# A change to a kernel

A Trainium2 kernel in Tile for eight cores. Each change is traced through the code before it is run; then its result is given, and at the end why.

## The inputs

From the reference program:

~~~python
kernel_name = 'mk_sandwich_d1_jaxref_r8_128839'
~~~

The reference program's inputs, by name, type and shape, before any split over the cores:

~~~text
L0_attn_x: bfloat16 [4, 256, 256]
L0_attn_wq: bfloat16 [256, 16, 128]
L0_attn_wk: bfloat16 [256, 16, 128]
L0_attn_wv: bfloat16 [256, 16, 128]
L0_attn_wo: bfloat16 [16, 128, 256]
L0_ffn_router_weight: bfloat16 [16, 256]
L0_ffn_router_bias: bfloat16 [16]
L0_ffn_gate_up_proj: bfloat16 [16, 256, 512]
L0_ffn_gate_up_proj_bias: bfloat16 [16, 512]
L0_ffn_down_proj: bfloat16 [16, 256, 256]
L0_ffn_down_proj_bias: bfloat16 [16, 256]
~~~

## The kernel

This version passes the check below.

~~~python
import math
import ml_dtypes
import numpy as np
import concourse.dve_ops as dve_ops
from concourse import bass, mybir
from concourse.kernels.custom_comms.operand import DstId, remote_transfer
from concourse.masks import make_identity
from concourse.replica_groups import (
    PhysicalAddress,
    get_dma_mask_from_physical,
    logical_to_physical_core_id,
)
A = mybir.AluOpType
F = mybir.ActivationFunctionType
AX = mybir.AxisListType
BF = mybir.dt.bfloat16
F32 = mybir.dt.float32
EPS = 1e-5
ALPHA = 1.702
SILU_CAP = ALPHA * 7.0 / (1.0 + math.exp(-ALPHA * 7.0))
CORES = [list(range(8))]
def input_shard_spec():
    return {
        "L0_attn_x": (("core_a", "core_b"), None, None),
        "L0_attn_wq": (None, "hbm", None),
        "L0_attn_wk": (None, "hbm", None),
        "L0_attn_wv": (None, "hbm", None),
        "L0_attn_wo": ("hbm", None, None),
    }
def _pair_writes(arm):
    node = arm.node_id_4 & 1
    first = arm.logical - arm.logical % 8
    me = arm.logical % 8
    taken, writes = 0, []
    for g in range(2):
        pd = logical_to_physical_core_id((first + (me & ~1) + g) % 128, node, trn_type="TRN2")
        free = get_dma_mask_from_physical(arm.pa.phys, pd) & ~taken
        engines = [e for e in range(16) if free >> e & 1][:8]
        mask = sum(1 << e for e in engines)
        taken |= mask
        pa = PhysicalAddress.from_phys(pd)
        writes.append((g, DstId(rid=arm.pa.rid, pnc=pa.pnc), mask, len(engines)))
    return me & 1, writes
def kernel(tc, ins, outs):
    nc = tc.nc
    pe, act, dve, pool, sp = nc.tensor, nc.scalar, nc.vector, nc.gpsimd, nc.sync
    x_in = ins["L0_attn_x"]
    out = outs[0]
    pos = np.arange(256, dtype=np.float32)[None, :]
    fr = (10000.0 ** (-np.arange(64, dtype=np.float32) / 64.0)).astype(np.float32)
    rad = np.tile(fr[:, None] * pos, (2, 1))
    cos_t = np.cos(rad)
    sin_t = np.stack([np.sin(rad), -np.sin(rad)], axis=1)
    tables = np.concatenate([cos_t, sin_t.reshape(128, 512)], axis=1).astype(ml_dtypes.bfloat16)
    rope_d = nc.inline_tensor(tables, name="rope_tables")
    sb = tc.sbuf_pool(name="sb", bufs=1)
    wk2 = tc.sbuf_pool(name="wk2", bufs=2)
    ps = tc.psum_pool(name="ps", bufs=1)
    with sb as sb, wk2 as w2, ps as ps:
        def mm_psum(dt=F32, n=512):
            return ps.tile([128, n], dt, name="mm", bufs=3)
        g = sp.partition_id() % 2
        x_sb = sb.tile([128, 2, 256], BF, name="x_sb")
        sp.dma_start(out=x_sb[:], in_=x_in[0].rearrange("(t p) m -> p t m", p=128))
        wq = sb.tile([128, 2, 1024], BF, name="wq")
        wk = sb.tile([128, 2, 1024], BF, name="wk")
        wv = sb.tile([128, 2, 1024], BF, name="wv")
        wo = sb.tile([128, 8, 256], BF, name="wo")
        rope = sb.tile([128, 768], BF, name="rope")
        def wview(n):
            return ins[n].rearrange("(p k) h d -> p k (h d)", k=2)
        for hh in range(2):
            cols = slice(512 * hh, 512 * hh + 512)
            sp.dma_start(out=wq[:, :, cols], in_=wview("L0_attn_wq")[:, :, cols])
            sp.dma_start(out=wk[:, :, cols], in_=wview("L0_attn_wk")[:, :, cols])
        act.dma_start(out=rope[:], in_=rope_d[:])
        sp.dma_start(out=wv[:], in_=wview("L0_attn_wv"))
        sp.dma_start(out=wo[:], in_=ins["L0_attn_wo"].rearrange("h d m -> d h m"))
        x_own = sb.tile([64, 2, 256], BF, name="x_own")
        sp.dma_start(
            out=x_own[:],
            in_=x_in[0].rearrange("(t s p) m -> p s t m", s=2, p=64)[:, bass.ds(g, 1), :, :].rearrange(
                "p s t m -> p (s t) m"
            ),
        )
        rw_sb = sb.tile([16, 256], BF, name="rw_sb")
        rb_sb = sb.tile([1, 16], BF, name="rb_sb")
        gub_sb = sb.tile([16, 512], BF, name="gub_sb")
        db_sb = sb.tile([16, 256], BF, name="db_sb")
        act.dma_start(out=rw_sb[:], in_=ins["L0_ffn_router_weight"][:, :])
        act.dma_start(out=rb_sb[:], in_=ins["L0_ffn_router_bias"][None, :])
        act.dma_start(out=gub_sb[:], in_=ins["L0_ffn_gate_up_proj_bias"][:, :])
        act.dma_start(out=db_sb[:], in_=ins["L0_ffn_down_proj_bias"][:, :])
        gu = sb.tile([128, 16, 2, 512], BF, name="gu")
        dn = sb.tile([128, 16, 2, 256], BF, name="dn")
        for q in range(8):
            es = slice(2 * q, 2 * q + 2)
            sp.dma_start(
                out=gu[:, es], in_=ins["L0_ffn_gate_up_proj"][es].rearrange("e (p k) f -> p e k f", k=2)
            )
            sp.dma_start(
                out=dn[:, es], in_=ins["L0_ffn_down_proj"][es].rearrange("e (p k) h -> p e k h", k=2)
            )
        ident = sb.tile([128, 128], BF, name="ident")
        make_identity(nc, ident[:])
        identf = sb.tile([128, 128], F32, name="identf")
        make_identity(nc, identf[:])
        mask = sb.tile([128, 128], BF, name="mask")
        pool.memset(mask[:], 0.0)
        pool.affine_select(
            out=mask[:], in_=mask[:], compare_op=A.is_ge, fill=-1e30, base=0, pattern=[[-1, 128]], channel_multiplier=1
        )
        halfneg = sb.tile([128, 1], F32, name="halfneg")
        pool.memset(halfneg[:], -0.5)
        ones_r = sb.tile([1, 64], F32, name="ones_r")
        pool.memset(ones_r[:], 1.0)
        rbf = sb.tile([1, 16], F32, name="rbf")
        dve.tensor_copy(rbf[:], rb_sb[:])
        def ln_stats(src, n):
            st = w2.tile([128, 6], F32, name="st", bufs=4)
            mv = w2.tile([128, 4], F32, name="mv", bufs=4)
            dve.bn_stats(st[:n], src)
            dve.bn_aggr(mv[:n, 0:2], st[:n])
            dve.tensor_scalar(mv[:n, 2:3], mv[:n, 1:2], EPS, None, A.add)
            pool.tensor_tensor(mv[:n, 3:4], mv[:n, 2:3], halfneg[:n], A.pow)
            return mv[:n, 0:1], mv[:n, 3:4]
        xn = sb.tile([128, 2, 256], BF, name="xn")
        xT = sb.tile([128, 2, 256], BF, name="xT")
        tp = ps.tile([128, 2, 2, 128], BF, name="pt")
        for t in range(2):
            m, r = ln_stats(x_sb[:, t, :], 128)
            dve.tensor_scalar(xn[:, t, :], x_sb[:, t, :], m, r, A.subtract, A.mult)
            for k in range(2):
                pe.transpose(tp[:, k, t, :], xn[:, t, k::2], ident[:])
        dve.tensor_copy(xT[:].rearrange("p k t -> p (k t)"), tp[:].rearrange("p k t i -> p (k t i)"))
        rwT = sb.tile([128, 2, 16], F32, name="rwT")
        bgT = sb.tile([128, 2, 16], F32, name="bgT")
        buT = sb.tile([128, 16, 2], BF, name="buT")
        tp2 = ps.tile([128, 6, 16], BF, name="pt")
        for k in range(2):
            pe.transpose(tp2[:, k, :], rw_sb[:, k::2], ident[:16, :16])
        for j in range(4):
            pe.transpose(tp2[:, 2 + j, :], gub_sb[:, j::4], ident[:16, :16])
        dve.tensor_copy(rwT[:], tp2[:, 0:2, :])
        dve.tensor_scalar(bgT[:], tp2[:, 2::2, :], ALPHA, None, A.mult)
        dve.tensor_scalar(buT[:].rearrange("p e f -> p f e"), tp2[:, 3::2, :], 1.0, None, A.add)
        qT = sb.tile([128, 4, 2, 256], BF, name="qT")
        kT = sb.tile([128, 4, 2, 256], BF, name="kT")
        for hp in range(4):
            for wt, dst, scale in ((wq, qT, 1.0 / 128.0), (wk, kT, 1.0)):
                p = mm_psum()
                wh = wt[:].rearrange("p k (h two f) -> p k h two f", h=8, two=2)
                for eo in range(2):
                    for k in range(2):
                        for r in range(2):
                            pe.matmul(
                                p[64 * r : 64 * r + 64, eo * 256 : eo * 256 + 256],
                                lhsT=wh[:, k, 2 * hp + r, eo, :],
                                rhs=xT[:, k, :],
                                start=(k == 0),
                                stop=(k == 1),
                            )
                qb = w2.tile([128, 2, 256], BF, name="qb", bufs=3)
                act.activation(qb[:].rearrange("p e t -> p (e t)"), p[:], F.Copy, scale=scale)
                a1 = w2.tile([128, 2, 256], BF, name="a1")
                a2 = w2.tile([128, 2, 256], BF, name="a2")
                dve.tensor_tensor(a1[:], qb[:], rope[:, 0:256].unsqueeze(1).broadcast_to([128, 2, 256]), A.mult)
                pool.tensor_tensor(
                    a2[:], qb[:], rope[:, 256:768].rearrange("p (e t) -> p e t", e=2), A.mult
                )
                for eo in range(2):
                    dve.tensor_tensor(dst[:, hp, eo, :], a1[:, eo, :], a2[:, 1 - eo, :], A.add)
        v_sb = sb.tile([128, 2, 1024], BF, name="v_sb")
        for t in range(2):
            for hh in range(2):
                p = mm_psum()
                for k in range(2):
                    pe.matmul(
                        p[:],
                        lhsT=xT[:, k, t * 128 : t * 128 + 128],
                        rhs=wv[:, k, hh * 512 : hh * 512 + 512],
                        start=(k == 0),
                        stop=(k == 1),
                    )
                act.activation(v_sb[:, t, hh * 512 : hh * 512 + 512], p[:], F.Copy)
        part = [sb.tile([128, 256], F32, name=f"part{t}") for t in range(2)]
        recv = [sb.tile([64, 2, 256], F32, name=f"recv{t}") for t in range(2)]
        last_exp = None
        for t in range(2):
            nk = t + 1
            per = 4 // nk
            oT = w2.tile([128, 8, 128], BF, name="oT")
            groups = 8 // (2 * per)
            for gi in range(groups):
                banks = [ps.tile([128, 512], F32, name=f"s{r}") for r in range(2)]
                for i in range(per):
                    hp = gi * per + i
                    for r in range(2):
                        rows = slice(64 * r, 64 * r + 64)
                        dst = banks[r][:, i * nk * 128 : (i + 1) * nk * 128]
                        for eo in range(2):
                            pe.matmul(
                                dst,
                                lhsT=qT[rows, hp, eo, t * 128 : t * 128 + 128],
                                rhs=kT[rows, hp, eo, 0 : nk * 128],
                                start=(eo == 0),
                                stop=False,
                            )
                    for r in range(2):
                        lo = (i * nk + t) * 128
                        pe.matmul(banks[r][:, lo : lo + 128], lhsT=ident[:], rhs=mask[:], start=False, stop=True)
                nmax = w2.tile([128, 2, 4], F32, name="nmax")
                rsum = w2.tile([128, 2, 4], F32, name="rsum")
                pexp = w2.tile([128, 2, 512], BF, name="pexp")
                for r in range(2):
                    dve.tensor_reduce(
                        nmax[:, r, 0:per],
                        banks[r][:].rearrange("p (i j) -> p i j", i=per),
                        AX.X,
                        A.max,
                        negate=True,
                    )
                for i in range(per):
                    for r in range(2):
                        sl = slice(i * nk * 128, (i + 1) * nk * 128)
                        last_exp = act.activation(
                            pexp[:, r, sl],
                            banks[r][:, sl],
                            F.Exp,
                            bias=nmax[:, r, i : i + 1],
                            accum_out=rsum[:, r, i : i + 1],
                        )
                rinv = w2.tile([128, 2, 4], F32, name="rinv")
                dve.reciprocal(rinv[:, :, 0:per], rsum[:, :, 0:per])
                pn = w2.tile([128, 2, 512], BF, name="pn")
                for i in range(per):
                    for r in range(2):
                        sl = slice(i * nk * 128, (i + 1) * nk * 128)
                        dve.tensor_scalar(pn[:, r, sl], pexp[:, r, sl], rinv[:, r, i : i + 1], None, A.mult)
                ptp = ps.tile([128, 2, 4, 128], BF, name="pt")
                for r in range(2):
                    for b in range(4):
                        pe.transpose(ptp[:, r, b, :], pn[:, r, b * 128 : b * 128 + 128], ident[:])
                pT = w2.tile([128, 2, 4, 128], BF, name="pT")
                dve.tensor_copy(pT[:].rearrange("p a b c -> p (a b c)"), ptp[:].rearrange("p a b c -> p (a b c)"))
                nh = 2 * per
                for half in range(nh // 4):
                    po = ps.tile([128, 4, 128], F32, name="po")
                    for j in range(4):
                        h = gi * nh + half * 4 + j
                        r, i = h % 2, (half * 4 + j) // 2
                        for kt in range(nk):
                            pe.matmul(
                                po[:, j, :],
                                lhsT=v_sb[:, kt, h * 128 : h * 128 + 128],
                                rhs=pT[:, r, i * nk + kt, :],
                                start=(kt == 0),
                                stop=(kt == nk - 1),
                            )
                    h0 = gi * nh + half * 4
                    act.activation(oT[:, h0 : h0 + 4, :], po[:], F.Copy)
            pr = ps.tile([128, 256], F32, name="acc")
            for h in range(8):
                pe.matmul(pr[:], lhsT=oT[:, h, :], rhs=wo[:, h, :], start=(h == 0), stop=(h == 7))
            act.activation(part[t][:], pr[:], F.Copy)
            with tc.collective(
                replica_groups=CORES, shared_outs=[recv[t][:]], sems=1, alternate_barrier_sems=True
            ) as cc:
                total = 0
                for arm in tc.SwitchCoreId([mybir.EngineType.Pool], n=512):
                    me, writes = _pair_writes(arm)
                    cc.remote_dma_fused(
                        [
                            remote_transfer(
                                dst_ids=[dst],
                                dma_engine_mask=m,
                                remote_sem=cc.sems[0].sem,
                                src=part[t][to * 64 : to * 64 + 64, :],
                                dst=recv[t][:, me, :],
                            )
                            for to, dst, m, n in writes
                        ]
                    )
                cc.wait_inc(cc.sems[0], 16, acquire=[recv[t][:]])
        for t in range(2):
            rs = w2.tile([64, 256], F32, name="rs")
            dve.tensor_tensor(rs[:], recv[t][:, 0, :], recv[t][:, 1, :], A.add)
            m, rstd = ln_stats(rs[:], 64)
            z = w2.tile([64, 256], F32, name="z")
            dve.tensor_scalar(z[:], rs[:], m, rstd, A.subtract, A.mult)
            x1 = w2.tile([64, 256], F32, name="x1")
            dve.tensor_tensor(x1[:], z[:], x_own[:, t, :], A.add)
            m, rstd = ln_stats(x1[:], 64)
            xn2 = w2.tile([64, 256], F32, name="xn2")
            dve.tensor_scalar(xn2[:], x1[:], m, rstd, A.subtract, A.mult)
            tpx = ps.tile([128, 2, 64], F32, name="pt")
            for k in range(2):
                pe.transpose(tpx[:, k, :], xn2[:, k::2], identf[:64, :64])
            xT2 = w2.tile([128, 2, 64], BF, name="xT2")
            xT2f = w2.tile([128, 2, 64], F32, name="xT2f")
            act.activation(xT2[:], tpx[:], F.Copy)
            dve.tensor_copy(xT2f[:], tpx[:])
            plg = ps.tile([64, 16], F32, name="acc")
            for k in range(2):
                pe.matmul(plg[:], lhsT=xT2f[:, k, :], rhs=rwT[:, k, :], start=(k == 0), stop=False)
            pe.matmul(plg[:], lhsT=ones_r[:], rhs=rbf[:], start=False, stop=True)
            lg = w2.tile([64, 16], F32, name="lg")
            dve.tensor_copy(lg[:], plg[:])
            top = w2.tile([64, 8], F32, name="top")
            dve.max(top[:], lg[:])
            nb = w2.tile([64, 1], F32, name="nb")
            dve.tensor_scalar(nb[:], top[:, 0:1], -0.5, None, A.mult)
            th = w2.tile([64, 16], F32, name="th")
            act.activation(th[:], lg[:], F.Tanh, bias=nb[:], scale=0.5)
            den = w2.tile([64, 16], F32, name="den")
            dve.tensor_scalar(den[:], th[:], -1.0, 1.0, A.mult, A.add)
            rden = w2.tile([64, 16], F32, name="rden")
            dve.reciprocal(rden[:], den[:])
            ex = w2.tile([64, 16], F32, name="ex")
            dve.scalar_tensor_tensor(ex[:], th[:], 1.0, rden[:], A.add, A.mult)
            em = w2.tile([64, 16], F32, name="em")
            es_ = w2.tile([64, 2], F32, name="es")
            dve.scalar_tensor_tensor(em[:], lg[:], top[:, 3:4], ex[:], A.is_ge, A.mult, accum_out=es_[:, 0:1])
            dve.reciprocal(es_[:, 1:2], es_[:, 0:1])
            sc = w2.tile([64, 16], BF, name="sc")
            dve.tensor_scalar(sc[:], em[:], es_[:, 1:2], None, A.mult)
            scb = w2.tile([128, 16, 64], BF, name="scb")
            for q in range(2):
                pb = mm_psum()
                for e in range(8):
                    pe.matmul(
                        pb[:, e * 64 : e * 64 + 64],
                        lhsT=sc[:, q * 8 + e : q * 8 + e + 1].broadcast_to([64, 128]),
                        rhs=ident[:64, :64],
                        start=True,
                        stop=True,
                    )
                act.activation(
                    scb[:, q * 8 : q * 8 + 8, :].rearrange("p e t -> p (e t)"), pb[:], F.Copy, scale=1.0 / ALPHA
                )
            psc = ps.tile([16, 64], BF, name="pt")
            pe.transpose(psc[:], sc[:], ident[:64, :64])
            scT = w2.tile([16, 64], BF, name="scT")
            dve.tensor_copy(scT[:], psc[:])
            acc = ps.tile([128, 2, 64], F32, name="acc")
            for hk in range(2):
                pe.matmul(acc[:, hk, :], lhsT=db_sb[:, hk * 128 : hk * 128 + 128], rhs=scT[:], start=(hk == 0), stop=False)
            for q in range(4):
                pg, pu = mm_psum(), mm_psum()
                for pt_, gu_i in ((pg, 0), (pu, 1)):
                    for e in range(4):
                        for ft in range(2):
                            o = (e * 2 + ft) * 64
                            for k in range(2):
                                pe.matmul(
                                    pt_[:, o : o + 64],
                                    lhsT=gu[:, 4 * q + e, k, 2 * ft + gu_i :: 4],
                                    rhs=xT2[:, k, :],
                                    start=(k == 0),
                                    stop=(k == 1),
                                )
                s_ = w2.tile([128, 4, 2, 64], BF, name="s_")
                with tc.issue_after(last_exp.ins):
                    for e in range(4):
                        for ft in range(2):
                            o = (e * 2 + ft) * 64
                            act.activation(
                                s_[:, e, ft, :],
                                pg[:, o : o + 64],
                                F.Silu,
                                bias=bgT[:, ft, 4 * q + e : 4 * q + e + 1],
                                scale=ALPHA,
                            )
                u_ = w2.tile([128, 4, 2, 64], BF, name="u_")
                bu = buT[:, 4 * q : 4 * q + 4, :].rearrange("p e f -> p (e f)").unsqueeze(2).broadcast_to([128, 8, 64])
                dve.custom_op(
                    dve_ops.TENSOR_ADD_SAT,
                    out=u_[:].rearrange("p e f t -> p (e f) t"),
                    in0=pu[:].rearrange("p (ef t) -> p ef t", t=64),
                    in1=bu,
                    s0=8.0,
                    s1=-6.0,
                )
                us = w2.tile([128, 4, 2, 64], BF, name="us")
                pool.tensor_tensor(
                    us[:], u_[:], scb[:, 4 * q : 4 * q + 4, :].unsqueeze(2).broadcast_to([128, 4, 2, 64]), A.mult
                )
                h_ = w2.tile([128, 4, 2, 64], BF, name="h_")
                dve.scalar_tensor_tensor(
                    h_[:].rearrange("p a b c -> p (a b c)"),
                    s_[:].rearrange("p a b c -> p (a b c)"),
                    SILU_CAP,
                    us[:].rearrange("p a b c -> p (a b c)"),
                    A.min,
                    A.mult,
                )
                for e in range(4):
                    for ft in range(2):
                        last = q == 3 and e == 3 and ft == 1
                        for hk in range(2):
                            pe.matmul(
                                acc[:, hk, :],
                                lhsT=dn[:, 4 * q + e, ft, hk * 128 : hk * 128 + 128],
                                rhs=h_[:, e, ft, :],
                                start=False,
                                stop=last and hk == 1,
                            )
            mo = w2.tile([128, 2, 64], F32, name="mo")
            act.activation(mo[:], acc[:], F.Copy)
            pm = ps.tile([64, 2, 128], F32, name="pt")
            for hk in range(2):
                pe.transpose(pm[:, hk, :], mo[:, hk, :], identf[:])
            pmf = pm[:].rearrange("p a b -> p (a b)")
            m, rstd = ln_stats(pmf, 64)
            z2 = w2.tile([64, 256], F32, name="z2")
            dve.tensor_scalar(z2[:], pmf, m, rstd, A.subtract, A.mult)
            y = w2.tile([64, 256], BF, name="y")
            dve.tensor_tensor(y[:], z2[:], x1[:], A.add)
            ya = sb.tile([64, 8, 256], BF, name=f"ya{t}")
            with tc.collective(replica_groups=CORES, shared_outs=[ya[:]], sems=1) as cc:
                inc = cc.remote_dma_broadcast_einops(ya[:], y[:], remote_sem=cc.sems[0], repeat="R p f -> S p R f")
                cc.wait_inc(cc.sems[0], inc, acquire=[ya[:]])
            for s, eng in ((0, sp), (1, act)):
                lo = t * 128 + s * 64
                eng.dma_start(
                    out=out[:, lo : lo + 64, :].rearrange("b p m -> p b m"),
                    in_=ya[:].rearrange("p (b s) m -> p s b m", s=2)[:, s],
                )
~~~

## The check

Each version is built for the chip and then run in the instruction-level simulator with its race detector on. The run must end, and the outputs must be finite and agree with the reference within bounds. A version can fail by a data race, a semaphore race, a deadlock, NaN or inf, wrong values, a read of memory that it has not written, or a refusal by the build. The simulator fills memory that was never written with NaN and refuses most reads of bytes that still belong to an earlier tile. Tile gives a tile its slot at its first write; tiles of one tag take their slots in the order in which the code first writes them, while other ready work may be reordered; a deadlock over slots is found when the kernel is built.

## Change 1, to the kernel above

~~~diff
--- before.py
+++ after.py
@@ -48,34 +48,36 @@
     out = outs[0]
     pos = np.arange(256, dtype=np.float32)[None, :]
     fr = (10000.0 ** (-np.arange(64, dtype=np.float32) / 64.0)).astype(np.float32)
-    rad = np.tile(fr[:, None] * pos, (2, 1))
-    cos_t = np.cos(rad)
-    sin_t = np.stack([np.sin(rad), -np.sin(rad)], axis=1)
-    tables = np.concatenate([cos_t, sin_t.reshape(128, 512)], axis=1).astype(ml_dtypes.bfloat16)
-    rope_d = nc.inline_tensor(tables, name="rope_tables")
+    rad = np.tile(fr[:, None] * pos, (2, 1)).reshape(128, 2, 1, 128)
+    tables = np.concatenate([np.cos(rad), -np.sin(rad), np.sin(rad)], axis=2).reshape(128, 768)
+    rope_d = nc.inline_tensor(tables.astype(ml_dtypes.bfloat16), name="rope_tables")
     sb = tc.sbuf_pool(name="sb", bufs=1)
     wk2 = tc.sbuf_pool(name="wk2", bufs=2)
     ps = tc.psum_pool(name="ps", bufs=1)
     with sb as sb, wk2 as w2, ps as ps:
         def mm_psum(dt=F32, n=512):
-            return ps.tile([128, n], dt, name="mm", bufs=3)
-        g = sp.partition_id() % 2
-        x_sb = sb.tile([128, 2, 256], BF, name="x_sb")
-        sp.dma_start(out=x_sb[:], in_=x_in[0].rearrange("(t p) m -> p t m", p=128))
-        wq = sb.tile([128, 2, 1024], BF, name="wq")
-        wk = sb.tile([128, 2, 1024], BF, name="wk")
+            return ps.tile([128, n], dt, name="mm", bufs=4)
+        def pt_psum(shape, dt):
+            return ps.tile(shape, dt, name="pt", bufs=2)
+        x_sb = [sb.tile([128, 256], BF, name=f"x{t}") for t in range(2)]
+        sp.dma_start(out=x_sb[0][:], in_=x_in[0, 0:128, :])
+        act.dma_start(out=x_sb[1][:], in_=x_in[0, 128:256, :])
+        wq = [sb.tile([128, 2, 512], BF, name=f"wq{c}") for c in range(2)]
+        wk = [sb.tile([128, 2, 512], BF, name=f"wk{c}") for c in range(2)]
         wv = sb.tile([128, 2, 1024], BF, name="wv")
         wo = sb.tile([128, 8, 256], BF, name="wo")
-        rope = sb.tile([128, 768], BF, name="rope")
+        rope = sb.tile([128, 2, 3, 128], BF, name="rope")
         def wview(n):
             return ins[n].rearrange("(p k) h d -> p k (h d)", k=2)
-        for hh in range(2):
-            cols = slice(512 * hh, 512 * hh + 512)
-            sp.dma_start(out=wq[:, :, cols], in_=wview("L0_attn_wq")[:, :, cols])
-            sp.dma_start(out=wk[:, :, cols], in_=wview("L0_attn_wk")[:, :, cols])
-        act.dma_start(out=rope[:], in_=rope_d[:])
+        for c in range(2):
+            cols = slice(512 * c, 512 * c + 512)
+            sp.dma_start(out=wq[c][:], in_=wview("L0_attn_wq")[:, :, cols])
+            sp.dma_start(out=wk[c][:], in_=wview("L0_attn_wk")[:, :, cols])
+            if c == 0:
+                sp.dma_start(out=rope[:], in_=rope_d[:].rearrange("p (t c i) -> p t c i", t=2, c=3))
         sp.dma_start(out=wv[:], in_=wview("L0_attn_wv"))
         sp.dma_start(out=wo[:], in_=ins["L0_attn_wo"].rearrange("h d m -> d h m"))
+        g = sp.partition_id() % 2
         x_own = sb.tile([64, 2, 256], BF, name="x_own")
         sp.dma_start(
             out=x_own[:],
@@ -87,186 +89,180 @@
         rb_sb = sb.tile([1, 16], BF, name="rb_sb")
         gub_sb = sb.tile([16, 512], BF, name="gub_sb")
         db_sb = sb.tile([16, 256], BF, name="db_sb")
-        act.dma_start(out=rw_sb[:], in_=ins["L0_ffn_router_weight"][:, :])
-        act.dma_start(out=rb_sb[:], in_=ins["L0_ffn_router_bias"][None, :])
-        act.dma_start(out=gub_sb[:], in_=ins["L0_ffn_gate_up_proj_bias"][:, :])
-        act.dma_start(out=db_sb[:], in_=ins["L0_ffn_down_proj_bias"][:, :])
-        gu = sb.tile([128, 16, 2, 512], BF, name="gu")
-        dn = sb.tile([128, 16, 2, 256], BF, name="dn")
-        for q in range(8):
-            es = slice(2 * q, 2 * q + 2)
-            sp.dma_start(
-                out=gu[:, es], in_=ins["L0_ffn_gate_up_proj"][es].rearrange("e (p k) f -> p e k f", k=2)
-            )
-            sp.dma_start(
-                out=dn[:, es], in_=ins["L0_ffn_down_proj"][es].rearrange("e (p k) h -> p e k h", k=2)
-            )
+        sp.dma_start(out=rw_sb[:], in_=ins["L0_ffn_router_weight"][:, :])
+        sp.dma_start(out=gub_sb[:], in_=ins["L0_ffn_gate_up_proj_bias"][:, :])
+        sp.dma_start(out=rb_sb[:], in_=ins["L0_ffn_router_bias"][None, :])
+        sp.dma_start(out=db_sb[:], in_=ins["L0_ffn_down_proj_bias"][:, :])
+        gu = [sb.tile([128, 4, 2, 512], BF, name=f"gu{q}") for q in range(4)]
+        dn = [sb.tile([128, 4, 2, 256], BF, name=f"dn{q}") for q in range(4)]
+        for q in range(4):
+            for hf in range(2):
+                es = slice(4 * q + 2 * hf, 4 * q + 2 * hf + 2)
+                sp.dma_start(
+                    out=gu[q][:, 2 * hf : 2 * hf + 2],
+                    in_=ins["L0_ffn_gate_up_proj"][es].rearrange("e (p k) f -> p e k f", k=2),
+                )
+            es = slice(4 * q, 4 * q + 4)
+            sp.dma_start(out=dn[q][:], in_=ins["L0_ffn_down_proj"][es].rearrange("e (p k) h -> p e k h", k=2))
         ident = sb.tile([128, 128], BF, name="ident")
         make_identity(nc, ident[:])
-        identf = sb.tile([128, 128], F32, name="identf")
-        make_identity(nc, identf[:])
         mask = sb.tile([128, 128], BF, name="mask")
         pool.memset(mask[:], 0.0)
         pool.affine_select(
             out=mask[:], in_=mask[:], compare_op=A.is_ge, fill=-1e30, base=0, pattern=[[-1, 128]], channel_multiplier=1
         )
-        halfneg = sb.tile([128, 1], F32, name="halfneg")
-        pool.memset(halfneg[:], -0.5)
+        identf = sb.tile([128, 128], F32, name="identf")
+        pool.tensor_copy(identf[:], ident[:])
         ones_r = sb.tile([1, 64], F32, name="ones_r")
         pool.memset(ones_r[:], 1.0)
-        rbf = sb.tile([1, 16], F32, name="rbf")
-        dve.tensor_copy(rbf[:], rb_sb[:])
         def ln_stats(src, n):
             st = w2.tile([128, 6], F32, name="st", bufs=4)
             mv = w2.tile([128, 4], F32, name="mv", bufs=4)
             dve.bn_stats(st[:n], src)
             dve.bn_aggr(mv[:n, 0:2], st[:n])
-            dve.tensor_scalar(mv[:n, 2:3], mv[:n, 1:2], EPS, None, A.add)
-            pool.tensor_tensor(mv[:n, 3:4], mv[:n, 2:3], halfneg[:n], A.pow)
-            return mv[:n, 0:1], mv[:n, 3:4]
-        xn = sb.tile([128, 2, 256], BF, name="xn")
-        xT = sb.tile([128, 2, 256], BF, name="xT")
-        tp = ps.tile([128, 2, 2, 128], BF, name="pt")
+            pool.tensor_scalar(mv[:n, 2:3], mv[:n, 1:2], EPS, -0.5, A.add, A.pow)
+            return mv[:n, 0:1], mv[:n, 2:3]
+        xT = []
         for t in range(2):
-            m, r = ln_stats(x_sb[:, t, :], 128)
-            dve.tensor_scalar(xn[:, t, :], x_sb[:, t, :], m, r, A.subtract, A.mult)
+            m, r = ln_stats(x_sb[t][:], 128)
+            xn = w2.tile([128, 256], BF, name="xn")
+            dve.tensor_scalar(xn[:], x_sb[t][:], m, r, A.subtract, A.mult)
+            tp = pt_psum([128, 2, 128], BF)
             for k in range(2):
-                pe.transpose(tp[:, k, t, :], xn[:, t, k::2], ident[:])
-        dve.tensor_copy(xT[:].rearrange("p k t -> p (k t)"), tp[:].rearrange("p k t i -> p (k t i)"))
-        rwT = sb.tile([128, 2, 16], F32, name="rwT")
-        bgT = sb.tile([128, 2, 16], F32, name="bgT")
-        buT = sb.tile([128, 16, 2], BF, name="buT")
-        tp2 = ps.tile([128, 6, 16], BF, name="pt")
-        for k in range(2):
-            pe.transpose(tp2[:, k, :], rw_sb[:, k::2], ident[:16, :16])
-        for j in range(4):
-            pe.transpose(tp2[:, 2 + j, :], gub_sb[:, j::4], ident[:16, :16])
-        dve.tensor_copy(rwT[:], tp2[:, 0:2, :])
-        dve.tensor_scalar(bgT[:], tp2[:, 2::2, :], ALPHA, None, A.mult)
-        dve.tensor_scalar(buT[:].rearrange("p e f -> p f e"), tp2[:, 3::2, :], 1.0, None, A.add)
-        qT = sb.tile([128, 4, 2, 256], BF, name="qT")
-        kT = sb.tile([128, 4, 2, 256], BF, name="kT")
-        for hp in range(4):
-            for wt, dst, scale in ((wq, qT, 1.0 / 128.0), (wk, kT, 1.0)):
-                p = mm_psum()
-                wh = wt[:].rearrange("p k (h two f) -> p k h two f", h=8, two=2)
-                for eo in range(2):
-                    for k in range(2):
-                        for r in range(2):
-                            pe.matmul(
-                                p[64 * r : 64 * r + 64, eo * 256 : eo * 256 + 256],
-                                lhsT=wh[:, k, 2 * hp + r, eo, :],
-                                rhs=xT[:, k, :],
-                                start=(k == 0),
-                                stop=(k == 1),
-                            )
-                qb = w2.tile([128, 2, 256], BF, name="qb", bufs=3)
-                act.activation(qb[:].rearrange("p e t -> p (e t)"), p[:], F.Copy, scale=scale)
-                a1 = w2.tile([128, 2, 256], BF, name="a1")
-                a2 = w2.tile([128, 2, 256], BF, name="a2")
-                dve.tensor_tensor(a1[:], qb[:], rope[:, 0:256].unsqueeze(1).broadcast_to([128, 2, 256]), A.mult)
-                pool.tensor_tensor(
-                    a2[:], qb[:], rope[:, 256:768].rearrange("p (e t) -> p e t", e=2), A.mult
-                )
-                for eo in range(2):
-                    dve.tensor_tensor(dst[:, hp, eo, :], a1[:, eo, :], a2[:, 1 - eo, :], A.add)
-        v_sb = sb.tile([128, 2, 1024], BF, name="v_sb")
+                pe.transpose(tp[:, k, :], xn[:, k::2], ident[:])
+            xt = sb.tile([128, 2, 128], BF, name=f"xT{t}")
+            dve.tensor_copy(xt[:], tp[:])
+            xT.append(xt)
+        part = [sb.tile([128, 256], F32, name=f"part{t}") for t in range(2)]
+        recv = [sb.tile([64, 2, 256], F32, name=f"recv{t}") for t in range(2)]
+        last_exp = None
+        kT, v_sb = {}, []
         for t in range(2):
+            qT = {}
+            for c in range(2):
+                for wt, name, scale in ((wq, "qT", 1.0 / 128.0), (wk, "kT", 1.0)):
+                    p = mm_psum()
+                    wh = wt[c][:].rearrange("p k (h two f) -> p k h two f", h=4, two=2)
+                    for hp in range(2):
+                        for eo in range(2):
+                            o = (hp * 2 + eo) * 128
+                            for k in range(2):
+                                for r in range(2):
+                                    pe.matmul(
+                                        p[64 * r : 64 * r + 64, o : o + 128],
+                                        lhsT=wh[:, k, 2 * hp + r, eo, :],
+                                        rhs=xT[t][:, k, :],
+                                        start=(k == 0),
+                                        stop=(k == 1),
+                                    )
+                    qb = w2.tile([128, 2, 2, 128], BF, name="qb", bufs=3)
+                    act.activation(qb[:].rearrange("p h e t -> p (h e t)"), p[:], F.Copy, scale=scale)
+                    a1 = w2.tile([128, 2, 2, 128], BF, name="a1")
+                    a2 = w2.tile([128, 2, 2, 128], BF, name="a2")
+                    dve.tensor_tensor(
+                        a1[:].rearrange("p h e t -> p (h e) t"),
+                        qb[:].rearrange("p h e t -> p (h e) t"),
+                        rope[:, t, 0:1, :].broadcast_to([128, 4, 128]),
+                        A.mult,
+                    )
+                    eng2 = pool if (name == "kT" or c == 1) else dve
+                    eng2.tensor_tensor(
+                        a2[:],
+                        qb[:, :, ::-1, :],
+                        rope[:, t, 1:3, :].unsqueeze(1).broadcast_to([128, 2, 2, 128]),
+                        A.mult,
+                    )
+                    dst = sb.tile([128, 2, 2, 128], BF, name=f"{name}{t}{c}")
+                    dve.tensor_tensor(dst[:], a1[:], a2[:], A.add)
+                    if name == "qT":
+                        qT[c] = dst
+                    else:
+                        kT[t, c] = dst
+            v_t = sb.tile([128, 1024], BF, name=f"v{t}")
             for hh in range(2):
                 p = mm_psum()
                 for k in range(2):
                     pe.matmul(
                         p[:],
-                        lhsT=xT[:, k, t * 128 : t * 128 + 128],
+                        lhsT=xT[t][:, k, :],
                         rhs=wv[:, k, hh * 512 : hh * 512 + 512],
                         start=(k == 0),
                         stop=(k == 1),
                     )
-                act.activation(v_sb[:, t, hh * 512 : hh * 512 + 512], p[:], F.Copy)
-        part = [sb.tile([128, 256], F32, name=f"part{t}") for t in range(2)]
-        recv = [sb.tile([64, 2, 256], F32, name=f"recv{t}") for t in range(2)]
-        last_exp = None
-        for t in range(2):
+                act.activation(v_t[:, hh * 512 : hh * 512 + 512], p[:], F.Copy)
+            v_sb.append(v_t)
             nk = t + 1
-            per = 4 // nk
-            oT = w2.tile([128, 8, 128], BF, name="oT")
-            groups = 8 // (2 * per)
-            for gi in range(groups):
-                banks = [ps.tile([128, 512], F32, name=f"s{r}") for r in range(2)]
-                for i in range(per):
-                    hp = gi * per + i
-                    for r in range(2):
-                        rows = slice(64 * r, 64 * r + 64)
-                        dst = banks[r][:, i * nk * 128 : (i + 1) * nk * 128]
+            oT = [w2.tile([128, 4, 128], BF, name=f"oT{c}") for c in range(2)]
+            for c in range(2):
+                banks = [mm_psum() for r in range(2)]
+                for hp in range(2):
+                    for kt in range(nk):
+                        lo = (hp * nk + kt) * 128
                         for eo in range(2):
-                            pe.matmul(
-                                dst,
-                                lhsT=qT[rows, hp, eo, t * 128 : t * 128 + 128],
-                                rhs=kT[rows, hp, eo, 0 : nk * 128],
-                                start=(eo == 0),
-                                stop=False,
-                            )
-                    for r in range(2):
-                        lo = (i * nk + t) * 128
-                        pe.matmul(banks[r][:, lo : lo + 128], lhsT=ident[:], rhs=mask[:], start=False, stop=True)
-                nmax = w2.tile([128, 2, 4], F32, name="nmax")
-                rsum = w2.tile([128, 2, 4], F32, name="rsum")
-                pexp = w2.tile([128, 2, 512], BF, name="pexp")
+                            for r in range(2):
+                                rows = slice(64 * r, 64 * r + 64)
+                                pe.matmul(
+                                    banks[r][:, lo : lo + 128],
+                                    lhsT=qT[c][rows, hp, eo, :],
+                                    rhs=kT[kt, c][rows, hp, eo, :],
+                                    start=(eo == 0),
+                                    stop=(eo == 1 and kt < t),
+                                )
+                        if kt == t:
+                            for r in range(2):
+                                pe.matmul(
+                                    banks[r][:, lo : lo + 128], lhsT=ident[:], rhs=mask[:], start=False, stop=True
+                                )
+                n = nk * 128
+                nmax = w2.tile([128, 2, 2], F32, name="nmax")
+                rsum = w2.tile([128, 2, 2], F32, name="rsum")
+                rinv = w2.tile([128, 2, 2], F32, name="rinv")
+                pexp = w2.tile([128, 2, 2, n], BF, name="pexp")
                 for r in range(2):
                     dve.tensor_reduce(
-                        nmax[:, r, 0:per],
-                        banks[r][:].rearrange("p (i j) -> p i j", i=per),
+                        nmax[:, r, :],
+                        banks[r][:, 0 : 2 * n].rearrange("p (i j) -> p i j", i=2),
                         AX.X,
                         A.max,
                         negate=True,
                     )
-                for i in range(per):
-                    for r in range(2):
-                        sl = slice(i * nk * 128, (i + 1) * nk * 128)
+                    for i in range(2):
                         last_exp = act.activation(
-                            pexp[:, r, sl],
-                            banks[r][:, sl],
+                            pexp[:, r, i, :],
+                            banks[r][:, i * n : i * n + n],
                             F.Exp,
                             bias=nmax[:, r, i : i + 1],
                             accum_out=rsum[:, r, i : i + 1],
                         )
-                rinv = w2.tile([128, 2, 4], F32, name="rinv")
-                dve.reciprocal(rinv[:, :, 0:per], rsum[:, :, 0:per])
-                pn = w2.tile([128, 2, 512], BF, name="pn")
-                for i in range(per):
-                    for r in range(2):
-                        sl = slice(i * nk * 128, (i + 1) * nk * 128)
-                        dve.tensor_scalar(pn[:, r, sl], pexp[:, r, sl], rinv[:, r, i : i + 1], None, A.mult)
-                ptp = ps.tile([128, 2, 4, 128], BF, name="pt")
+                pn = w2.tile([128, 2, 2, n], BF, name="pn")
+                ptp = pt_psum([128, 2, 2, nk, 128], BF)
+                pT = w2.tile([128, 2, 2, nk, 128], BF, name="pT")
+                po = ps.tile([128, 4, 128], F32, name="po")
                 for r in range(2):
-                    for b in range(4):
-                        pe.transpose(ptp[:, r, b, :], pn[:, r, b * 128 : b * 128 + 128], ident[:])
-                pT = w2.tile([128, 2, 4, 128], BF, name="pT")
-                dve.tensor_copy(pT[:].rearrange("p a b c -> p (a b c)"), ptp[:].rearrange("p a b c -> p (a b c)"))
-                nh = 2 * per
-                for half in range(nh // 4):
-                    po = ps.tile([128, 4, 128], F32, name="po")
-                    for j in range(4):
-                        h = gi * nh + half * 4 + j
-                        r, i = h % 2, (half * 4 + j) // 2
+                    dve.reciprocal(rinv[:, r, :], rsum[:, r, :])
+                    for i in range(2):
+                        dve.tensor_scalar(pn[:, r, i, :], pexp[:, r, i, :], rinv[:, r, i : i + 1], None, A.mult)
+                        for kt in range(nk):
+                            pe.transpose(ptp[:, r, i, kt, :], pn[:, r, i, kt * 128 : kt * 128 + 128], ident[:])
+                    dve.tensor_copy(pT[:, r], ptp[:, r])
+                    for i in range(2):
+                        h = 4 * c + 2 * i + r
                         for kt in range(nk):
                             pe.matmul(
-                                po[:, j, :],
-                                lhsT=v_sb[:, kt, h * 128 : h * 128 + 128],
-                                rhs=pT[:, r, i * nk + kt, :],
+                                po[:, 2 * i + r, :],
+                                lhsT=v_sb[kt][:, h * 128 : h * 128 + 128],
+                                rhs=pT[:, r, i, kt, :],
                                 start=(kt == 0),
                                 stop=(kt == nk - 1),
                             )
-                    h0 = gi * nh + half * 4
-                    act.activation(oT[:, h0 : h0 + 4, :], po[:], F.Copy)
+                act.activation(oT[c][:], po[:], F.Copy)
             pr = ps.tile([128, 256], F32, name="acc")
             for h in range(8):
-                pe.matmul(pr[:], lhsT=oT[:, h, :], rhs=wo[:, h, :], start=(h == 0), stop=(h == 7))
+                pe.matmul(pr[:], lhsT=oT[h // 4][:, h % 4, :], rhs=wo[:, h, :], start=(h == 0), stop=(h == 7))
             act.activation(part[t][:], pr[:], F.Copy)
             with tc.collective(
                 replica_groups=CORES, shared_outs=[recv[t][:]], sems=1, alternate_barrier_sems=True
             ) as cc:
-                total = 0
                 for arm in tc.SwitchCoreId([mybir.EngineType.Pool], n=512):
                     me, writes = _pair_writes(arm)
                     cc.remote_dma_fused(
@@ -282,30 +278,45 @@
                         ]
                     )
                 cc.wait_inc(cc.sems[0], 16, acquire=[recv[t][:]])
+            if t == 0:
+                rbf = sb.tile([1, 16], F32, name="rbf")
+                dve.tensor_copy(rbf[:], rb_sb[:])
+                rwT = sb.tile([128, 2, 16], F32, name="rwT")
+                bgT = sb.tile([128, 2, 16], F32, name="bgT")
+                buT = sb.tile([128, 16, 2], BF, name="buT")
+                tp2 = pt_psum([128, 6, 16], BF)
+                for k in range(2):
+                    pe.transpose(tp2[:, k, :], rw_sb[:, k::2], ident[:16, :16])
+                for j in range(4):
+                    pe.transpose(tp2[:, 2 + j, :], gub_sb[:, j::4], ident[:16, :16])
+                dve.tensor_copy(rwT[:], tp2[:, 0:2, :])
+                dve.tensor_scalar(bgT[:], tp2[:, 2::2, :], ALPHA, None, A.mult)
+                dve.tensor_scalar(buT[:].rearrange("p e f -> p f e"), tp2[:, 3::2, :], 1.0, None, A.add)
         for t in range(2):
             rs = w2.tile([64, 256], F32, name="rs")
             dve.tensor_tensor(rs[:], recv[t][:, 0, :], recv[t][:, 1, :], A.add)
             m, rstd = ln_stats(rs[:], 64)
-            z = w2.tile([64, 256], F32, name="z")
-            dve.tensor_scalar(z[:], rs[:], m, rstd, A.subtract, A.mult)
+            nms = w2.tile([64, 1], F32, name="nms")
+            dve.tensor_scalar(nms[:], m, rstd, -1.0, A.mult, A.mult)
+            x1s = w2.tile([64, 256], F32, name="x1s")
+            dve.scalar_tensor_tensor(x1s[:], rs[:], rstd, x_own[:, t, :], A.mult, A.add)
             x1 = w2.tile([64, 256], F32, name="x1")
-            dve.tensor_tensor(x1[:], z[:], x_own[:, t, :], A.add)
-            m, rstd = ln_stats(x1[:], 64)
+            act.activation(x1[:], x1s[:], F.Identity, bias=nms[:])
+            m, rstd = ln_stats(x1s[:], 64)
             xn2 = w2.tile([64, 256], F32, name="xn2")
-            dve.tensor_scalar(xn2[:], x1[:], m, rstd, A.subtract, A.mult)
-            tpx = ps.tile([128, 2, 64], F32, name="pt")
+            dve.tensor_scalar(xn2[:], x1s[:], m, rstd, A.subtract, A.mult)
+            tpx = pt_psum([128, 2, 64], F32)
             for k in range(2):
                 pe.transpose(tpx[:, k, :], xn2[:, k::2], identf[:64, :64])
             xT2 = w2.tile([128, 2, 64], BF, name="xT2")
             xT2f = w2.tile([128, 2, 64], F32, name="xT2f")
             act.activation(xT2[:], tpx[:], F.Copy)
             dve.tensor_copy(xT2f[:], tpx[:])
-            plg = ps.tile([64, 16], F32, name="acc")
+            plg = pt_psum([64, 16], F32)
             for k in range(2):
                 pe.matmul(plg[:], lhsT=xT2f[:, k, :], rhs=rwT[:, k, :], start=(k == 0), stop=False)
             pe.matmul(plg[:], lhsT=ones_r[:], rhs=rbf[:], start=False, stop=True)
-            lg = w2.tile([64, 16], F32, name="lg")
-            dve.tensor_copy(lg[:], plg[:])
+            lg = plg
             top = w2.tile([64, 8], F32, name="top")
             dve.max(top[:], lg[:])
             nb = w2.tile([64, 1], F32, name="nb")
@@ -338,7 +349,7 @@
                 act.activation(
                     scb[:, q * 8 : q * 8 + 8, :].rearrange("p e t -> p (e t)"), pb[:], F.Copy, scale=1.0 / ALPHA
                 )
-            psc = ps.tile([16, 64], BF, name="pt")
+            psc = pt_psum([16, 64], BF)
             pe.transpose(psc[:], sc[:], ident[:64, :64])
             scT = w2.tile([16, 64], BF, name="scT")
             dve.tensor_copy(scT[:], psc[:])
@@ -354,7 +365,7 @@
                             for k in range(2):
                                 pe.matmul(
                                     pt_[:, o : o + 64],
-                                    lhsT=gu[:, 4 * q + e, k, 2 * ft + gu_i :: 4],
+                                    lhsT=gu[q][:, e, k, 2 * ft + gu_i :: 4],
                                     rhs=xT2[:, k, :],
                                     start=(k == 0),
                                     stop=(k == 1),
@@ -400,14 +411,14 @@
                         for hk in range(2):
                             pe.matmul(
                                 acc[:, hk, :],
-                                lhsT=dn[:, 4 * q + e, ft, hk * 128 : hk * 128 + 128],
+                                lhsT=dn[q][:, e, ft, hk * 128 : hk * 128 + 128],
                                 rhs=h_[:, e, ft, :],
                                 start=False,
                                 stop=last and hk == 1,
                             )
             mo = w2.tile([128, 2, 64], F32, name="mo")
             act.activation(mo[:], acc[:], F.Copy)
-            pm = ps.tile([64, 2, 128], F32, name="pt")
+            pm = pt_psum([64, 2, 128], F32)
             for hk in range(2):
                 pe.transpose(pm[:, hk, :], mo[:, hk, :], identf[:])
             pmf = pm[:].rearrange("p a b -> p (a b)")
~~~

### Trace

1. Hunks in order.
 - Rope table becomes (t, [cos, -sin, sin], 128).
 - `mm` goes to 4 slots; `pt` gets a helper with 2 slots; tags `s0` and `s1` go.
 - `x_sb`, `wq`, `wk`, `gu`, `dn` are split into lists; some loads move between queues.
 - `identf` is copied from `ident`; `halfneg` goes; `ln_stats` does add and pow in one Pool instruction.
 - Projection, rope and V move inside the `t` loop, projection and rope per half `c`; the rope reads `qb[:, :, ::-1, :]`.
 - Scores, softmax and the PV products are re-indexed by `c`, `hp`, `r`.
 - The router and bias transposes move after the first collective.
 - `x1` is formed from `x1s` and `nms`; `lg` becomes the PSUM tile `plg`; expert indices use `gu[q]` and `dn[q]`.

2. PSUM banks. Before: `mm` 3, `pt` 1, `s0`, `s1`, `po`, `acc`, which is 8. After: 4 + 2 + 1 + 1 = 8. The largest `pt` tile is `[128, 2, 2, nk, 128]` BF: 2·2·2·128·2 = 2048 bytes at `nk=2`, exactly one bank. The Trainium skill gives 8 banks of 2 KiB, so it fits.

3. Rope values. The old code gave dst[0] = q0·cos + a2[1] with a2[1] = q1·(-sin), and dst[1] = q1·cos + q0·sin. Now a2[0] = qb[1]·rope[1] = q1·(-sin) and a2[1] = qb[0]·rope[2] = q0·sin. `rad` reshaped to (128, 2, 1, 128) puts position t·128+i at [t, i]; concatenation on axis 2 yields 3 planes, and 2·3·128 = 768 matches the load's `(t c i)`. Same values.

4. Is `qb[:, :, ::-1, :]` legal? Its free pattern is h step 256, e step -128, t step 1: three free dims. The unchanged `us` multiply already carries three free dims through `tensor_tensor`. The skill's VectorE rules admit a step of -1 along the innermost dim for a fast mode; negative outer steps are not ruled out. Whether the slice syntax accepts -1 is not printed. The broadcasts are `[128,1,128]` to `[128,4,128]` and `[128,1,2,128]` to `[128,2,2,128]`, both consistent. This leaves a residual build risk but no printed fault.

5. Projection groups. In a bank, for (hp, eo): k=0 r=0 starts on partitions 0-63, k=0 r=1 starts on 64-127, then both k=1. Does one start clear another open group's bits? A start clears bank × written quadrants; r=0 owns quadrants 0-1 and r=1 owns 2-3. The next column block starts only after k=1 of both. The last block is o = (1·2+1)·128 = 384, ending at 512. No open group is cut.

6. Score groups. At t=0, c=0, hp=0, kt=0: lo=0; eo=0 starts in each bank, eo=1 adds, then `kt == t` adds the mask with `stop=True`. hp=1 uses lo=128. The reduction reads `0 : 2 * n` = 256, all written. At t=1: hp=0 kt=0 lo=0 stops at eo=1; kt=1 lo=128 takes the mask; hp=1 ends at 512. Starts come only after the previous group in that bank is complete. Row tile r writes only bank r, apart from the full-height mask matmuls, which share row groups with both. The two different half-height row tiles therefore never meet in one bank.

7. Head indices. `wq[c]` holds heads 4c to 4c+3, and `2 * hp + r` selects within it, so the head is 4c+2·hp+r. PV uses `h = 4 * c + 2 * i + r` with i=hp, writes `po[:, 2 * i + r, :]`, and the output projection reads `oT[h // 4][:, h % 4, :]`. For h=7: c=1, i=1, r=1, slot 3. `kT[kt, c]` and `v_sb[kt]` exist for every kt ≤ t, since tile t is built before its attention.

8. Softmax per r. `nmax[:, r, :]` is written before its two exps, `rsum[:, r, :]` by both exps before `rinv[:, r, :]`. `pn[:, r, i, kt*128...]` is written before its transposes. Could the DVE copy of `ptp[:, 0]` collide with the transposes into `ptp[:, 1]` in the same bank? Tile serializes two engines on one bank within a tensor. PV groups in `po` run kt to completion before the next start, so later clears leave finished data.

9. Slots and deadlock. `mm`: four q/k tiles, two V tiles, then per c two banks, first written in order r=0, r=1; each is released by its ACT or DVE readers, none of which waits on a later `mm` tile. `pt` in the expert phase: `tpx`, `plg`, `psc`, `pm`. `psc` needs `sc`, which needs the last read of `plg`, but `psc` takes the slot of `tpx`, freed by its two copies. `pm` takes the slot of `plg`, freed at `em`. `acc` no longer carries `plg`; it follows pr0, pr1, acc0, acc1. `issue_after(last_exp.ins)` points backwards to t=1's last exp. No cycle.

10. `plg` as operand: `dve.max`, the tanh and `em` read PSUM; `em` has `ex` and `top` in SBUF, one PSUM tensor input only. ACT and DVE readers of the bank are ordered by Tile. All three read after the `stop=True` matmul.

11. `ln_stats`: (var + EPS) pow -0.5 on Pool, SBUF only, returned from column 2, which is written; column 3 is unread. Pool pow was already in use with the same operand order. `pool.tensor_copy(identf[:], ident[:])` follows `make_identity`, with Tile's dependency.

12. `x1`: nms = -m·rstd; x1s = rs·rstd + x; x1 = x1s + nms, equal to the old sum. The second norm takes stats of `x1s`, shifted per row by a constant, and subtracts that shifted mean: the same `xn2`. `y` reads `x1`, not `x1s`. `nms` is fp32 `[64,1]`, a proper bias.

13. Experts and moved reads. `gu[q][:, 2*hf : 2*hf+2]` loads experts 4q+2hf and the next; local `e` is 4q+e; `dn[q]` likewise. `rbf`, `rwT`, `bgT` and `buT` are written at `t == 0` before the second loop reads them. The name `x1` occurs in pools `sb` and `w2`, separate pools with separate slots. `n = nk * 128` shadows nothing read later: the helpers and the comprehension bind their own.

14. Collectives keep order, payload and count: 8 + 8 increments at most against `wait_inc(..., 16)` as printed, with `recv` unchanged. Removing `total` removes no wait.

15. No fault follows from the printed lines. The riskiest new access is the reversed read `qb[:, :, ::-1, :]`; its values are closed by `rope[:, t, 1:3, :]` holding -sin then sin. The remaining doubt is build acceptance of it and of the two-operation Pool `pow`. The forecast is a pass.

Verdict before the run: it passes the check (chance of passing: 82 in 100).

### Result

The version was refused by the build.

~~~text
AssertionError: tensor_scalar on nc.gpsimd: op0=add and op1=pow must each be one of bypass, add, subtract, mult, max, min, is_equal, is_gt, is_ge, is_le, is_lt, the Pool engine's TENSOR_SCALAR op set (neuron-cc: NCC_IXCG966 "Instruction engine check failed (Pool)"; a bit-vector op pair is a Vector-engine-only form there, NCC_IBIR766). not_equal and the bit-vector ops run on nc.vector.tensor_scalar; divide, pow, mod and abs_max on neither engine's tensor_scalar
~~~

## Trying a fix

The message refuses a `tensor_scalar` on `nc.gpsimd` with `op0=add` and `op1=pow`: `pow` is outside the Pool op set that it lists. The only such call is the line in `ln_stats` that the change wrote, `pool.tensor_scalar(mv[:n, 2:3], mv[:n, 1:2], EPS, -0.5, A.add, A.pow)`. Step 15 named its acceptance only as a doubt. The passing kernel raised to the power by `pool.tensor_tensor` against `halfneg`, a different instruction. Moving the line to `dve` cannot help, since the message allows `pow` on neither engine's `tensor_scalar`. To keep `pow`, the repair must supply the exponent as a tensor and do the addition separately. The single helper serves all its callers, and no other printed `tensor_scalar` uses `pow`, so `halfneg` and the two instructions return there only.

~~~diff
--- before.py
+++ after.py
@@ -114,4 +114,6 @@
         identf = sb.tile([128, 128], F32, name="identf")
         pool.tensor_copy(identf[:], ident[:])
+        halfneg = sb.tile([128, 1], F32, name="halfneg")
+        pool.memset(halfneg[:], -0.5)
         ones_r = sb.tile([1, 64], F32, name="ones_r")
         pool.memset(ones_r[:], 1.0)
@@ -121,6 +123,7 @@
             dve.bn_stats(st[:n], src)
             dve.bn_aggr(mv[:n, 0:2], st[:n])
-            pool.tensor_scalar(mv[:n, 2:3], mv[:n, 1:2], EPS, -0.5, A.add, A.pow)
-            return mv[:n, 0:1], mv[:n, 2:3]
+            dve.tensor_scalar(mv[:n, 2:3], mv[:n, 1:2], EPS, None, A.add)
+            pool.tensor_tensor(mv[:n, 3:4], mv[:n, 2:3], halfneg[:n], A.pow)
+            return mv[:n, 0:1], mv[:n, 3:4]
         xT = []
         for t in range(2):
~~~

Both restored instructions passed the build in the first kernel, with the same operands and dtypes. `mv` already has four columns, and `halfneg` adds one fp32 column, 4 bytes per partition, written before any use. No PSUM slot changes. The remaining risk is a second fault that the refusal hid, such as the reversed read `qb[:, :, ::-1, :]` or the readers of `plg` in PSUM. The trace found neither at fault, so a pass is likely. Chance of passing: 83 in 100.

The patched version passed the check.

The patched version passed, so the build accepts the separate add and power and no second fault shows; the reversed read and the PSUM readers of `plg` passed with it. It was not run on a chip. The patch cures the fault for the check and gives up only the fused Pool instruction and the removal of `halfneg`. An add alone by `pool.tensor_scalar` would also fit the listed set, but no run tested it.

## Why change 1 failed

An ALU operation has to belong to the set of the instruction and engine that carry it. The build's message is the source of that rule. Before the change, `pool.tensor_tensor` carried the power, with the exponent in the tile `halfneg`, while `dve.tensor_scalar` did only the add; that instruction form protected the lines.

On a chip. The build refuses this version, so no program exists and nothing reaches a chip.

The trace in hindsight. Step 11 went wrong. It closed the line with "Pool pow was already in use with the same operand order." What was in use was a two-tensor instruction; the change made it one with two immediates. Legality was carried from one instruction to another without a check that the operation belongs to the new one. The diff showed the contrast: the removed lines put the add on `dve.tensor_scalar` and kept a whole `halfneg` tile just to feed pow as a tensor. That hinted that the scalar form might be unavailable, though the set itself is not printed in the code.

Step 15 did name build acceptance of the two-operation Pool `pow` as a doubt, but called the reversed read `qb[:, :, ::-1, :]` the riskiest new access. That read is unchanged in the patched version, which passed, so its doubt is void for this check.

To carry over. When a change fuses two instructions or moves an ALU operation from `tensor_tensor` to `tensor_scalar`, check that each operation is in the set of that instruction on that engine.
